# A change to a kernel

A Trainium2 kernel in raw Bass. Each change is traced through the code before it is run; then its result is given, and at the end why.

## The inputs

From the reference program:

~~~python
kernel_name = 'mk_prb_d1_jaxref_r4_7d77a6'
~~~

The reference program's inputs, by name, type and shape:

~~~text
L0_attn_queries: float32 [4, 1024, 256]
L0_attn_Wq: float32 [256, 1024]
L0_attn_Wkv: float32 [256, 2048]
L0_attn_Wout: float32 [1024, 256]
L0_attn_bout: float32 [256]
L0_ffn_w_gate: float32 [704, 256]
L0_ffn_w_up: float32 [704, 256]
L0_ffn_w_down: float32 [256, 704]
~~~

## The kernel

This version passes the check below. Parts that the changes do not touch are left out, as marked.

~~~python
from contextlib import ExitStack
import numpy as np
import concourse.bass as bass
from concourse import mybir
F32 = mybir.dt.float32
F32R = mybir.dt.float32r
I32 = mybir.dt.int32
ALU = mybir.AluOpType
ACT = mybir.ActivationFunctionType
AX = mybir.AxisListType
P = 128
BATCH, SEQ, D = 4, 1024, 256
HEADS, DH, ROT = 16, 64, 32
INNER = HEADS * DH
FF = 704
BLOCK16 = 16
TOK = BATCH * SEQ
TILES = TOK // P
DC = D // P
FT = -(-FF // P)
FPAD = FT * P
FH = FF // 2
PAIRS = INNER // P
STEPS = BATCH * PAIRS
QT = SEQ // P
WP = 2 * P
GRP = 4
GCOL = GRP * P
SCALE = DH ** -0.5
EPS = 1e-5
# ... lines 31 to 33 left out
HI, LO = 0, 1
PARTS = ((HI, HI), (LO, HI), (HI, LO))
class Chain:
    def __init__(self, eng, sem):
        self.eng, self.sem, self.base, self.n = eng, sem, 0, 0
    def turn(self, base):
        self.base, self.n = base, 0
    def mark(self, ins):
        ins.then_inc(self.sem, 1)
        self.n += 1
    def wait(self):
        self.eng.wait_ge(self.sem, self.base + self.n)
    def link(self, ins, beside=None):
        self.mark(ins)
        if beside:
            beside()
        self.wait()
# ... lines 51 to 54 left out
def scale_steps(v, src, tmp):
    nb = src.shape[1] // BLOCK16
    amax, scale, inv = (a[:, 0:nb] for a in tmp[0:3])
    return [
        lambda: v.tensor_reduce(amax, blocks(src), axis=AX.X, op=ALU.max, apply_absolute_value=True),
        lambda: v.tensor_scalar(scale, amax, 1.0 / 6.0, 1e-12, ALU.mult, ALU.max),
        lambda: v.tensor_scalar(inv, scale, TIE_DOWN, None, ALU.mult),
        lambda: v.reciprocal(inv, inv),
    ]
def block_scales(nc, chain, src, tmp, beside=()):
    for k, step in enumerate(scale_steps(nc.vector, src, tmp)):
        chain.link(step(), beside[k] if k < len(beside) else None)
def round_steps(v, m_v, src, dst, tmp):
    cols = src.shape[1]
    scale, inv = (a[:, 0:cols // BLOCK16] for a in tmp[1:3])
    y, m = (a[:, 0:cols] for a in tmp[3:5])
    return [
        lambda: v.tensor_tensor(blocks(y), blocks(src), spread(inv), ALU.mult),
        lambda: m_v.tensor_scalar(m.bitcast(I32), y.bitcast(I32), EXPONENT, None, ALU.bitwise_and),
        lambda: m_v.tensor_scalar(m, m, 1.0, ROUND_AT, ALU.max, ALU.mult),
        lambda: v.tensor_tensor(y, y, m, ALU.add),
        lambda: v.tensor_tensor(y, y, m, ALU.subtract),
        lambda: v.tensor_tensor(blocks(dst), blocks(y), spread(scale), ALU.mult),
    ]
def round_blocks(nc, chain, src, dst, tmp, beside=()):
    *steps, last = round_steps(nc.vector, nc.vector, src, dst, tmp)
    for k, step in enumerate(steps):
        chain.link(step(), beside[k] if k < len(beside) else None)
    return last()
SCALE_OPS = 4
X_OPS = SCALE_OPS + 2
H_OPS = SCALE_OPS + 3
def prepare_part(nc, sb, psum, sem, io, kept):
    w_in = sb("w_in", [P, 2, FT * D], F32)
    wd_in = sb("wd_in", [P, DC * FPAD], F32)
    wq8 = sb("wq8", [P, 2, FT * D], F32)
    wd8 = sb("wd8", [P, DC * FPAD], F32)
    y = sb("y", [P, FT * D], F32)
    m = sb("m", [P, FT * D], F32)
    amax = sb("amax", [P, FT * D // BLOCK16], F32)
# ... lines 95 to 131 stand in the diff
            yield src[:, 0:FF], [wgT[:, h, c, w, :] for h in (HI, LO)]
        else:
            k = min(4, FT - c)
            yield src[:, 0:k * D], [wdT[:, c * D:(c + k) * D]]
# ... lines 136 to 195 stand in the diff
            def low_parts(n):
                dve.wait_ge(high_out, n + 1)
                for src, dst in outputs(n, *units[n]):
                    last = nc.vector.tensor_tensor(dst[LO], src, dst[HI].bitcast(F32), ALU.subtract)
                last.then_inc(low_out, 1)
            def low_x(t):
# ... lines 202 to 246 stand in the diff
                act.wait_ge(turned, n + 1)
# ... lines 248 to 264 stand in the diff
                    act.wait_ge(xT_stored[t % 4], 16 * (t // 4))
                nc.scalar.activation(xT[t % 4][:, HI, :, :], xt_ps[t % 2][:, 0:D].rearrange("p (c n) -> p c n", c=DC),
                                     ACT.Copy).then_inc(t_high, 1)
            def copy_v(t, k):
                act.wait_ge(v_mult, 2 * t + k + 1)
# ... lines 270 to 299 stand in the diff
        def _(pe):
            def turn_x(t):
                pe.wait_ge(t_normed, t + 1)
# ... lines 303 to 309 stand in the diff
                for k in range(2):
                    if t:
                        pe.wait_ge(v_copied, 2 * t + k - 1)
                    i = 0
                    for xs, ws in PARTS:
                        for c in range(DC):
                            ins = nc.tensor.matmul(v_ps[k][:, :], xT[t % 4][:, xs, c, :],
                                                   wv[:, ws, c * INNER + k * 512:c * INNER + (k + 1) * 512],
                                                   start=i == 0, stop=i == 3 * DC - 1)
                            i += 1
                    ins.then_inc(v_mult, 1)
            def turn_w(n):
                kind, w, c = units[n]
                pe.wait_ge(quantised, w + 1 if kind == "gu" else 3)
# ... lines 324 to 327 left out
                dst = ps[n % 2]
                if kind == "gu":
                    for t in range(FT):
                        last = nc.tensor.transpose(dst[:, t * P:(t + 1) * P],
                                                   wq8[:, w, t * D + c * P:t * D + (c + 1) * P], ident[:, :])
                else:
                    for j in range(c, min(c + 4, FT)):
                        for o in range(DC):
                            at = (j - c) * D + o * P
                            last = nc.tensor.transpose(dst[:, at:at + P],
                                                       wd8[:, o * FPAD + j * P:o * FPAD + (j + 1) * P], ident[:, :])
                last.then_inc(turned, 1)
            pe.wait_ge(tables_in, 16)
            turn_x(0)
            turn_x(1)
            pe.wait_ge(wv_ready, 1)
            for t in range(TILES):
                if t + 2 < TILES:
                    turn_x(t + 2)
                project_v(t)
                for n in TURN_AT.get(t, ()):
                    turn_w(n)
            for n in range(4, len(units)):
# ... lines 351 to 363 stand in the diff
    hq = sb("hq", [P, FPAD], F32)
    hT = sb("hT", [P, FT, P], F32)
    res = sb("res", [P, 2, D], F32)
    turn = psum("turn", [P, 2 * 512], F32)
    x_ps = psum("x_ps", [P, 512], F32)
# ... lines 369 to 384 stand in the diff
    def ahead(g, k):
        return type(g) is not int or g + k < NG
    def h_tmp(t):
        return tmp[0], scales[:, t % 2, :], *tmp[2:]
    def x_parts(t):
        return xqT[:, t], x_ps[:, 0:2 * P].rearrange("p (c n) -> p c n", c=DC)
    with nc.Block() as block:
# ... lines 392 to 431 stand in the diff
                                            up_ps[:, :, 0:FH], ALU.mult).then_inc(h_done, 1)
                    dve.wait_ge(h_done, n + 1)
                    block_scales(nc, chain, h[:, :], h_tmp(t), later)
                    if not (type(n) is int and n == 0):
                        dve.wait_ge(hq_ready, n)
                    scaled, masked, bounded, summed, _, _ = round_steps(nc.vector, nc.vector, h[:, :], hq[:, 0:FF], h_tmp(t))
                    for step in (scaled, masked, bounded):
                        chain.link(step())
                    summed().then_inc(h_summed, 1)
# ... lines 441 to 473 stand in the diff
                rounded().then_inc(h_rounded, 1)
                if not (type(n) is int and n == 0):
                    pool.wait_ge(h_turned, n)
# ... lines 477 to 489 stand in the diff
            def high_x(n, t):
# ... lines 491 to 504 stand in the diff
                    act.wait_ge(res_stored[t % 2], 16 * (g * 2 + t // 2))
                nc.scalar.activation(res[:, t % 2, :], down_ps[:, 0:D], ACT.Copy).then_inc(res_ready, 1)
            def high_h(n):
                act.wait_ge(h_turned, n + 1)
                if not (type(n) is int and n == 0):
                    act.wait_ge(down_done, n)
                nc.scalar.activation(hT[:, :, :], turn[:, 0:FPAD].rearrange("p (c n) -> p c n", c=FT),
                                     ACT.Copy).then_inc(h_high, 1)
# ... lines 513 to 518 left out
            def group(g, u):
                for t in range(GRP):
                    n = g * GRP + t
                    if t + 1 < GRP or ahead(g, 1):
                        silu(n + 1)
                    if ahead(g, 1):
                        high_x(n + GRP, t)
                    if t >= 2:
                        copy_rest(g, t - 2)
                    elif not (type(n) is int and n < 2):
# ... lines 529 to 551 stand in the diff
                for w, ps in enumerate((gate_ps, up_ps)):
                    if not (type(n) is int and n == 0):
                        pe.wait_ge(h_done if w else silu_done, n)
                    for a in range(2):
                        k = 0
                        for xs, ws in PARTS:
                            for c in range(DC):
                                ins = nc.tensor.matmul(ps[:, a, 0:FH], xqT[:, t, xs, c, :],
                                                       wgT[:, ws, c, w, a * FH:(a + 1) * FH],
                                                       start=k == 0, stop=k == 3 * DC - 1)
                                k += 1
                ins.then_inc(gate_up, 1)
            def turn_h(n):
                pe.wait_ge(hq_ready, n + 1)
                for j in range(FT):
                    ins = nc.tensor.transpose(turn[:, j * P:(j + 1) * P], hq[:, j * P:(j + 1) * P], ident[:, :])
                ins.then_inc(h_turned, 1)
            def down(n):
                pe.wait_ge(h_high, n + 1)
                if not (type(n) is int and n == 0):
                    pe.wait_ge(res_ready, n)
                for j in range(FT):
                    ins = nc.tensor.matmul(down_ps[:, 0:D], hT[:, j, :], wdT[:, j * D:(j + 1) * D], start=j == 0, stop=j == FT - 1)
                ins.then_inc(down_done, 1)
            def group(g, u):
                for t in range(GRP):
                    n = g * GRP + t
# ... lines 579 to 612 stand in the diff
        table[name, s, k] = len(table)
    for s in range(-2, STEPS + 1):
        for r in range(ROUNDS):
            if r == 1 and 0 <= s - 1 < STEPS:
                job("sum", s - 1, 1)
            if r == 5 and 0 <= s < STEPS:
                job("sum", s, 0)
            if r == 0 and 0 <= s < STEPS:
                job("turn", s, 1)
# ... lines 622 to 632 left out
def attention_part(nc, sb, psum, sem, io, kept):
    ident = kept["ident"]
# ... lines 635 to 640 left out
    xT = sb("xT", [P, QT, 2, DC, P], F32R)
# ... lines 642 to 666 left out
    tables_in, cleared = sem("a_tables_in"), sem("cleared")
# ... lines 668 to 674 left out
    scored, exp_done, pv_done, added = sem("scored"), sem("exp_done"), sem("pv_done"), sem("added")
# ... lines 676 to 836 left out
            def normalise(half):
                b = half % 2
                dve.wait_ge(inv_spread[b], 32 * (half // 2 + 1))
                dve.wait_ge(o_copied, half + 1)
                if half >= 2:
                    dve.wait_ge(o_stored[b], 16 * (half // 2))
                nc.vector.tensor_tensor(o_norm[b][:, :], o_raw[b][:, :], inv_rows[b][:, :], ALU.mult).then_inc(normed, 1)
# ... lines 844 to 1024 left out
def output_part(nc, sb, psum, sem, io, kept):
    wo = kept["wo"]
# ... lines 1027 to 1029 left out
    x_in = [sb(f"out_x{i}", [P, GRP, D], F32) for i in range(2)]
# ... lines 1031 to 1044 left out
    with nc.Block() as block:
# ... lines 1046 to 1075 left out
            def step(b, u, first):
                act.wait_ge(o_loaded[u], 16 * (b + 1))
                if not first:
                    act.wait_ge(mult_done, GRP * (b * 2 + u - 1))
                for t in range(GRP):
                    nc.scalar.activation(o_hl[u][:, HI, :, t * P:(t + 1) * P], o_in[u][:, :, t * P:(t + 1) * P],
                                         ACT.Copy).then_inc(o_high, 1)
            turns(act, step)
        @block.gpsimd
        def _(pool):
            def step(b, u, first):
                pool.wait_ge(rest_loaded[u], 32 * (b + 1))
                n = b * 2 + u
                nc.gpsimd.tensor_tensor(x_in[u][:, :, :], x_in[u][:, :, :], bout[:, :].unsqueeze(1).to_broadcast([P, GRP, D]),
                                        ALU.add).then_inc(x_added, 1)
                pool.wait_ge(x_added, n + 1)
                nc.gpsimd.tensor_tensor(rest[u][:, :, :], rest[u][:, :, :], x_in[u][:, :, :], ALU.add).then_inc(rest_ready, 1)
# ... lines 1093 to 1095 left out
        def _(dve):
            def split(n, u):
                for t in range(GRP):
                    cols = slice(t * P, (t + 1) * P)
                    dve.wait_ge(o_high, n * GRP + t + 1)
                    nc.vector.tensor_tensor(o_hl[u][:, LO, :, cols], o_in[u][:, :, cols],
                                            o_hl[u][:, HI, :, cols].bitcast(F32), ALU.subtract).then_inc(o_low, 1)
            def sums(b, u, first):
# ... lines 1104 to 1106 left out
                for t in range(GRP):
                    dve.wait_ge(mult_done, (b * 2 + u) * GRP + t + 1)
                    nc.vector.tensor_tensor(out[u][:, t, :], ps[t][:, 0:D], rest[u][:, t, :], ALU.add).then_inc(out_ready, 1)
# ... lines 1110 to 1123 left out
        def _(pe):
            def step(b, u, first):
                for t in range(GRP):
                    pe.wait_ge(o_low, (b * 2 + u) * GRP + t + 1)
                    if not (first and u == 0):
                        pe.wait_ge(out_ready, (b * 2 + u - 1) * GRP + t + 1)
                    k = 0
                    for os, ws in PARTS:
                        for c in range(PAIRS):
                            ins = nc.tensor.matmul(ps[t][:, 0:D], o_hl[u][:, os, c, t * P:(t + 1) * P],
                                                   wo[:, ws, c * D:(c + 1) * D], start=k == 0, stop=k == 3 * PAIRS - 1)
                            k += 1
                    ins.then_inc(mult_done, 1)
            turns(pe, step)
def build(nc, io):
    with ExitStack() as whole:
        def keep(name, shape, dt):
            return whole.enter_context(nc.sbuf_tensor(name, shape, dt))
        def sem(name):
            return whole.enter_context(nc.semaphore(name))
        kept = {
# ... lines 1145 to 1147 left out
        def part(body):
            with ExitStack() as ctx:
                body(nc,
                     lambda name, shape, dt: ctx.enter_context(nc.sbuf_tensor(name, shape, dt)),
                     lambda name, shape, dt: ctx.enter_context(nc.psum_tensor(name, shape, dt)),
                     sem, io, kept)
        with ExitStack() as early:
            def hold(name, shape, dt):
                kept[name] = early.enter_context(nc.sbuf_tensor(name, shape, dt))
            hold("x_all", [P, TILES * D], F32)
            hold("mean", [P, TILES], F32)
            hold("rstd", [P, TILES], F32)
# ... lines 1160 to 1165 stand in the diff
        part(output_part)
def shape_constants():
    inv_freq = (np.float32(1.0) / np.float32(10000.0) ** (np.arange(0, ROT, 2, dtype=np.float32) / np.float32(ROT))).astype(np.float32)
    ang = np.arange(SEQ, dtype=np.float32)[:, None] * inv_freq[None, :]
    cos, sin = np.cos(ang), np.sin(ang)
    turn = np.zeros((P, 2, SEQ), np.float32)
    turn[:, 0] = 1.0
# ... lines 1173 to 1178 left out
def kernel(L0_attn_queries, L0_attn_Wq, L0_attn_Wkv, L0_attn_Wout, L0_attn_bout, L0_ffn_w_gate, L0_ffn_w_up, L0_ffn_w_down):
# ... lines 1180 to 1184 left out
    w_pairs = np.concatenate([by_pair(L0_attn_Wq), by_pair(wkv[:, :INNER])], -1)
# ... lines 1186 to 1198 left out
    io = {k[len("in_"):]: nc.dram_tensor(k, a.shape, F32, kind="ExternalInput").ap() for k, a in arrays.items()}
    io["out"] = nc.dram_tensor("out", (TILES, P, D), F32, kind="ExternalOutput").ap()
    io["wp_scratch"] = nc.dram_tensor("wp_scratch", (PAIRS, P, 2, DC * WP), F32).ap()
    io["xn_scratch"] = nc.dram_tensor("xn_scratch", (TILES, P, 2 * DC * P), F32).ap()
    io["v_scratch"] = nc.dram_tensor("v_scratch", (TILES, P, INNER), F32).ap()
    io["part_scratch"] = nc.dram_tensor("part_scratch", (TILES, P, D), F32).ap()
    io["o_scratch"] = nc.dram_tensor("o_scratch", (STEPS, P, SEQ), F32).ap()
    io["sum_scratch"] = nc.dram_tensor("sum_scratch", (2, 2, GCOL), F32).ap()
    io["inv_scratch"] = nc.dram_tensor("inv_scratch", (2, 2, GCOL), F32).ap()
# ... lines 1208 to 1210 left out
~~~

## The check

Each version is built for the chip and then run in the instruction-level simulator with its race detector on. The run must end, and the outputs must be finite and agree with the reference within bounds. A version can fail by a data race, a semaphore race, a deadlock, NaN or inf, wrong values, a read of memory that it has not written, or a refusal by the build. The simulator fills memory that was never written with NaN and refuses most reads of bytes that still belong to an earlier tile. The race detector takes semaphore waits and drains, with what follows from them, as order. Queue order serves between TensorE's matmuls and transposes, except in the row-tile case below; on another engine it does not order a compute instruction's write after an earlier compute instruction's read, whatever the distance. It also counts as data races, when nothing orders them, two engines on one PSUM bank and 32-partition quadrant, reads included; two matmuls from different row tiles of one tiling mode into one bank and quadrant; and two Pool instructions in which different Q7 cores both read or both write the same 16 partitions, the cores being counted from each operand's start partition. A wait on an engine's compute instruction covers its earlier compute instructions. Most reads of SBUF or PSUM bytes last written under another tensor's name are refused, padding included.

## Change 1, to the kernel above

~~~diff
--- before.py
+++ after.py
@@ -95,37 +95,44 @@
     scale = sb("scale", [P, FT * D // BLOCK16], F32)
     inv = sb("inv", [P, FT * D // BLOCK16], F32)
     tmp = (amax, scale, inv, y, m)
-    wp_in = sb("wp_in", [P, 2, DC * WP], F32)
-    wp_hl = sb("wp_hl", [P, 2, 2, DC * WP], F32R)
-    wo_in = sb("wo_in", [P, PAIRS * D], F32)
     wv_in = sb("wv_in", [P, DC * INNER], F32)
     wv = sb("wv", [P, 2, DC * INNER], F32R)
     stats = sb("stats", [P, TILES, 6], F32)
     ln = [sb(f"ln{i}", [P, TILES], F32) for i in range(5)]
-    xn = [sb(f"p_xn{i}", [P, D], F32) for i in range(2)]
-    xT = [sb(f"p_xT{i}", [P, 2, DC, P], F32R) for i in range(4)]
-    v_out = [sb(f"v_out{i}", [P, INNER], F32) for i in range(2)]
+    x_tmp = [tuple(sb(f"x_{name}{i}", [P, GRP * D // n], F32)
+                   for name, n in (("amax", BLOCK16), ("scale", BLOCK16), ("inv", BLOCK16), ("y", 1), ("m", 1))) for i in range(2)]
     ps = [psum(f"wps{i}", [P, 2 * 512], F32) for i in range(2)]
     xt_ps = [psum(f"xt_ps{i}", [P, 512], F32) for i in range(2)]
     v_ps = [psum(f"v_ps{i}", [P, 512], F32) for i in range(2)]
     tables_in, w_ff_in = sem("tables_in"), [sem(f"w_ff_in{i}") for i in range(3)]
-    x_in, wp_loaded = [sem(f"x_in{i}") for i in range(4)], [sem(f"wp_loaded{i}") for i in range(2)]
+    x_in = [sem(f"x_in{i}") for i in range(4)]
     pads, chain_s, quantised = sem("pads"), sem("w_chain"), sem("w_quantised")
     turned, high_out, low_out = sem("w_turned"), sem("w_high_out"), sem("w_low_out")
-    wp_high, wp_low, wp_stored = sem("wp_high"), sem("wp_low"), [sem(f"wp_stored{i}") for i in range(2)]
-    wo_loaded, wo_high, stats_done = sem("wo_loaded"), sem("wo_high"), sem("stats_done")
+    stats_done, x_steps, y_ready, x_chain = sem("stats_done"), sem("x_steps"), sem("y_ready"), sem("x_chain")
+    x_quantised = sem("x_quantised")
     wv_loaded, wv_high, wv_ready = sem("wv_in_loaded"), sem("wv_high"), sem("wv_ready")
     var_ready, sd_ready, ln_ready = sem("var_ready"), sem("sd_ready"), sem("ln_ready")
     t_normed, t_turned, t_high, t_low = sem("t_normed"), sem("t_turned"), sem("t_high"), sem("t_low")
-    xT_stored = [sem(f"xT_stored{i}") for i in range(4)]
-    v_mult, v_copied, v_stored = sem("v_mult"), sem("v_copied"), [sem(f"v_stored{i}") for i in range(2)]
+    v_mult, v_copied = sem("v_mult"), sem("v_copied")
+    xT, v_out, xT_stored, v_stored = kept["p_xT"], kept["v_out"], kept["xT_stored"], kept["v_stored"]
     wgT, wdT, x_all, mean, rstd = kept["wgT"], kept["wdT"], kept["x_all"], kept["mean"], kept["rstd"]
-    ident, wo = kept["ident"], kept["wo"]
+    ident = kept["ident"]
     units = [("gu", w, c) for w in range(2) for c in range(DC)] + [("down", 0, j) for j in range(0, FT, 4)]
     CHUNK = TILES // 4
-    TURN_AT = {11: (0, 1), 22: (2, 3)}
-    HIGH_AT = {12: (0, 1), 23: (2, 3)}
-    PAIR_AT = {1 + 3 * pr: pr for pr in range(PAIRS)}
+    TURN_AT = {14: (0, 1), 24: (2, 3)}
+    HIGH_AT = {15: (0, 1), 25: (2, 3)}
+    LOW_AT = {17: (0, 1), 27: (2, 3)}
+    FIRST = (0, 1)
+    REST = (1, 4)
+    def normed_at(t):
+        return (3 + 2 * t, 4 + 2 * t) if t < 5 else (t + 8,) if t + 8 < TILES else ()
+    def x_slots():
+        table = {t: [] for t in range(TILES)}
+        for g in range(TILES // GRP):
+            at = 4 * g - 2 if g else 0
+            for wait, steps in ((0, (0, 1)), (1 if g else 0, (2, 3)), (3 if g else 1, (4, 5))):
+                table[at + wait] += [(g, k) for k in steps]
+        return table
     def outputs(n, kind, w, c):
         src = ps[n % 2]
         if kind == "gu":
@@ -136,60 +143,52 @@
     with nc.Block() as block:
         @block.sync
         def _(sp):
-            def load_pair(pr):
-                sp.dma_start(wp_in[:, pr % 2, :], io["w_pairs"][pr]).then_inc(wp_loaded[pr % 2], 16)
             def store_xT(t):
                 sp.wait_ge(t_low, t + 1)
                 sp.dma_start(io["xn_scratch"][t], xT[t % 4][:, :, :, :].rearrange("p h c n -> p (h c n)").bitcast(F32)).then_inc(xT_stored[t % 4], 16)
             def store_v(t):
                 sp.wait_ge(v_copied, 2 * t + 2)
                 sp.dma_start(io["v_scratch"][t], v_out[t % 2][:, :]).then_inc(v_stored[t % 2], 16)
-            full = FF // P
-            sp.dma_start(ident[:, :], io["tables"][:, 0:P]).then_inc(tables_in, 16)
-            for k in range(4):
+            def load_chunk(k):
                 sp.dma_start(x_all[:, k * CHUNK * D:(k + 1) * CHUNK * D].rearrange("p (t d) -> p t d", d=D),
                              io["x"][k * CHUNK * P:(k + 1) * CHUNK * P, :].rearrange("(t p) d -> p t d", p=P)).then_inc(x_in[k], 16)
+            full = FF // P
+            load_chunk(0)
+            sp.dma_start(ident[:, :], io["tables"][:, 0:P]).then_inc(tables_in, 16)
             sp.dma_start(wv_in[:, :], io["wv"]).then_inc(wv_loaded, 16)
+            for k in range(1, 4):
+                load_chunk(k)
             for w, name in enumerate(("w_gate", "w_up")):
                 rows = w_in[:, w, :].rearrange("p (t k) -> p t k", k=D)
                 sp.dma_start(rows[:, 0:full, :],
                              io[name][0:full * P, :].rearrange("(t p) k -> p t k", p=P)).then_inc(w_ff_in[w], 16)
                 sp.dma_start(rows[0:FF - full * P, full, :], io[name][full * P:FF, :]).then_inc(w_ff_in[w], 16)
-            load_pair(0)
-            load_pair(1)
             sp.dma_start(wd_in[:, :].rearrange("p (o k) -> p o k", o=DC)[:, :, 0:FF],
                          io["w_down"].rearrange("(o p) k -> p o k", p=P)).then_inc(w_ff_in[2], 16)
-            sp.dma_start(wo_in[:, :].rearrange("p (c n) -> p c n", c=PAIRS),
-                         io["Wout"].rearrange("(c p) n -> p c n", p=P)).then_inc(wo_loaded, 16)
             for t in range(TILES):
                 store_xT(t)
                 if t:
                     store_v(t - 1)
-                if t - 1 in PAIR_AT:
-                    pr = PAIR_AT[t - 1]
-                    sp.wait_ge(wp_low, pr + 1)
-                    sp.dma_start(io["wp_scratch"][pr], wp_hl[:, pr % 2, :, :].bitcast(F32)).then_inc(wp_stored[pr % 2], 16)
-                    if pr + 2 < PAIRS:
-                        load_pair(pr + 2)
             store_v(TILES - 1)
-            for u in range(2):
-                sp.wait_ge(wp_stored[u], 16 * PAIRS // 2)
-                sp.wait_ge(v_stored[u], 16 * TILES // 2)
-            for u in range(4):
-                sp.wait_ge(xT_stored[u], 16 * TILES // 4)
         @block.gpsimd
         def _(pool):
             used, full = FF % P, FF // P
             nc.gpsimd.memset(w_in[used:P, :, full * D:FT * D], 0.0).then_inc(pads, 1)
             pool.wait_ge(pads, 1)
             nc.gpsimd.memset(wd_in[:, :].rearrange("p (o k) -> p o k", o=DC)[:, :, FF:FPAD], 0.0).then_inc(pads, 1)
-            for pr in range(PAIRS):
-                u = pr % 2
-                pool.wait_ge(wp_high, pr + 1)
-                nc.gpsimd.tensor_tensor(wp_hl[:, u, LO, :], wp_in[:, u, :], wp_hl[:, u, HI, :].bitcast(F32),
-                                        ALU.subtract).then_inc(wp_low, 1)
-            pool.wait_ge(wo_high, 1)
-            nc.gpsimd.tensor_tensor(wo[:, LO, :], wo_in[:, :], wo[:, HI, :].bitcast(F32), ALU.subtract)
+            chain = Chain(pool, x_chain)
+            def quantise(g):
+                group = x_all[:, g * GRP * D:(g + 1) * GRP * D]
+                scaled, _, _, added, rounded, last = round_steps(nc.gpsimd, nc.vector, group, group, x_tmp[g % 2])
+                pool.wait_ge(x_steps, X_OPS * g + SCALE_OPS)
+                scaled().then_inc(y_ready, 1)
+                pool.wait_ge(x_steps, X_OPS * (g + 1))
+                chain.link(added())
+                chain.link(rounded())
+                pool.wait_ge(t_turned, GRP * (g + 1))
+                last().then_inc(x_quantised, 1)
+            for g in range(TILES // GRP):
+                quantise(g)
         @block.vector
         def _(dve):
             chain = Chain(dve, chain_s)
@@ -202,45 +201,79 @@
                 dve.wait_ge(t_high, t + 1)
                 nc.vector.tensor_tensor(xT[t % 4][:, LO, :, :], xt_ps[t % 2][:, 0:D].rearrange("p (c n) -> p c n", c=DC),
                                         xT[t % 4][:, HI, :, :].bitcast(F32), ALU.subtract).then_inc(t_low, 1)
-            for k in range(4):
-                dve.wait_ge(x_in[k], 16)
-                for t in range(CHUNK * k, CHUNK * (k + 1)):
-                    nc.vector.bn_stats(stats[:, t, :], x_all[:, t * D:(t + 1) * D]).then_inc(stats_done, 1)
-            dve.wait_ge(stats_done, TILES)
-            v = nc.vector
-            even, odd = stats[:, :, 1], stats[:, :, 4]
-            total, diff, spread, var, root = (a[:, :] for a in ln)
-            chain.link(v.tensor_tensor(total, even, odd, ALU.add))
-            chain.link(v.tensor_scalar(mean[:, :], total, 0.5, None, ALU.mult))
-            chain.link(v.tensor_tensor(diff, even, odd, ALU.subtract))
-            chain.link(v.tensor_tensor(spread, stats[:, :, 2], stats[:, :, 5], ALU.add))
-            chain.link(v.scalar_tensor_tensor(out=diff, in0=diff, scalar=0.25, in1=diff, op0=ALU.mult, op1=ALU.mult))
-            chain.link(v.scalar_tensor_tensor(out=var, in0=spread, scalar=1.0 / D, in1=diff, op0=ALU.mult, op1=ALU.add))
-            v.tensor_scalar(var, var, EPS, None, ALU.add).then_inc(var_ready, 1)
+            def x_step(g, k):
+                if k == 0:
+                    dve.wait_ge(t_normed, GRP * (g + 1))
+                    if g >= 2:
+                        dve.wait_ge(x_quantised, g - 1)
+                else:
+                    dve.wait_ge(x_steps, X_OPS * g + k)
+                if k == SCALE_OPS:
+                    dve.wait_ge(y_ready, g + 1)
+                group, tmp = x_all[:, g * GRP * D:(g + 1) * GRP * D], x_tmp[g % 2]
+                steps = scale_steps(nc.vector, group, tmp) + round_steps(nc.gpsimd, nc.vector, group, group, tmp)[1:3]
+                steps[k]().then_inc(x_steps, 1)
+            def row_stats(chunks):
+                for k in chunks:
+                    dve.wait_ge(x_in[k], 16)
+                    for t in range(CHUNK * k, CHUNK * (k + 1)):
+                        nc.vector.bn_stats(stats[:, t, :], x_all[:, t * D:(t + 1) * D]).then_inc(stats_done, 1)
+            def variance(lo, hi):
+                v, at = nc.vector, slice(lo * CHUNK, hi * CHUNK)
+                dve.wait_ge(stats_done, CHUNK * hi)
+                even, odd = stats[:, at, 1], stats[:, at, 4]
+                total, diff, spread, var, root = (a[:, at] for a in ln)
+                chain.link(v.tensor_tensor(total, even, odd, ALU.add))
+                chain.link(v.tensor_scalar(mean[:, at], total, 0.5, None, ALU.mult))
+                chain.link(v.tensor_tensor(diff, even, odd, ALU.subtract))
+                chain.link(v.tensor_tensor(spread, stats[:, at, 2], stats[:, at, 5], ALU.add))
+                chain.link(v.scalar_tensor_tensor(out=diff, in0=diff, scalar=0.25, in1=diff, op0=ALU.mult, op1=ALU.mult))
+                chain.link(v.scalar_tensor_tensor(out=var, in0=spread, scalar=1.0 / D, in1=diff, op0=ALU.mult, op1=ALU.add))
+                v.tensor_scalar(var, var, EPS, None, ALU.add).then_inc(var_ready, 1)
+            def rstd_shift(n, lo, hi):
+                v, at = nc.vector, slice(lo * CHUNK, hi * CHUNK)
+                total, _, _, var, root = (a[:, at] for a in ln)
+                dve.wait_ge(sd_ready, n + 1)
+                chain.link(v.reciprocal(root, root))
+                chain.link(v.tensor_tensor(total, root, root, ALU.mult))
+                chain.link(v.scalar_tensor_tensor(out=total, in0=total, scalar=-0.5, in1=var, op0=ALU.mult, op1=ALU.mult))
+                chain.link(v.scalar_tensor_tensor(out=rstd[:, at], in0=total, scalar=1.5, in1=root, op0=ALU.add, op1=ALU.mult))
+                v.scalar_tensor_tensor(out=kept["shift"][:, at], in0=mean[:, at], scalar=-1.0, in1=rstd[:, at],
+                                       op0=ALU.mult, op1=ALU.mult).then_inc(ln_ready, 1)
+            def weight_links():
+                for w in range(3):
+                    src, dst = (w_in[:, w, :], wq8[:, w, :]) if w < 2 else (wd_in[:, :], wd8[:, :])
+                    dve.wait_ge(w_ff_in[w], 32 if w < 2 else 16)
+                    for step in scale_steps(nc.vector, src, tmp):
+                        chain.mark(step())
+                        yield
+                    *steps, last = round_steps(nc.vector, nc.vector, src, dst, tmp)
+                    for step in steps:
+                        chain.mark(step())
+                        yield
+                    last().then_inc(quantised, 1)
+            row_stats([0])
+            variance(*FIRST)
+            rstd_shift(0, *FIRST)
             dve.wait_ge(wv_high, 1)
-            v.tensor_tensor(wv[:, LO, :], wv_in[:, :], wv[:, HI, :].bitcast(F32), ALU.subtract).then_inc(wv_ready, 1)
-            dve.wait_ge(sd_ready, 1)
-            chain.link(v.reciprocal(root, root))
-            chain.link(v.tensor_tensor(total, root, root, ALU.mult))
-            chain.link(v.scalar_tensor_tensor(out=total, in0=total, scalar=-0.5, in1=var, op0=ALU.mult, op1=ALU.mult))
-            chain.link(v.scalar_tensor_tensor(out=rstd[:, :], in0=total, scalar=1.5, in1=root, op0=ALU.add, op1=ALU.mult))
-            v.scalar_tensor_tensor(out=kept["shift"][:, :], in0=mean[:, :], scalar=-1.0, in1=rstd[:, :],
-                                   op0=ALU.mult, op1=ALU.mult).then_inc(ln_ready, 1)
+            nc.vector.tensor_tensor(wv[:, LO, :], wv_in[:, :], wv[:, HI, :].bitcast(F32), ALU.subtract).then_inc(wv_ready, 1)
             low_x(0)
             low_x(1)
+            row_stats([1, 2, 3])
+            variance(*REST)
+            rstd_shift(1, *REST)
             dve.wait_ge(pads, 2)
-            LINKS = SCALE_OPS + 5
-            for w in range(3):
-                src, dst = (w_in[:, w, :], wq8[:, w, :]) if w < 2 else (wd_in[:, :], wd8[:, :])
-                dve.wait_ge(w_ff_in[w], 32 if w < 2 else 16)
-                beside = [lambda t=2 + LINKS * w + k: low_x(t) for k in range(LINKS)]
-                block_scales(nc, chain, src, tmp, beside[0:SCALE_OPS])
-                if w:
-                    low_parts(2 * w - 2)
-                    low_parts(2 * w - 1)
-                round_blocks(nc, chain, src, dst, tmp, beside[SCALE_OPS:]).then_inc(quantised, 1)
-            for t in range(2 + 3 * LINKS, TILES):
-                low_x(t)
+            weights, slots = weight_links(), x_slots()
+            for t in range(TILES):
+                if t + 2 < TILES:
+                    low_x(t + 2)
+                for g, k in slots[t]:
+                    x_step(g, k)
+                for n in LOW_AT.get(t, ()):
+                    low_parts(n)
+                if t:
+                    chain.wait()
+                next(weights, None)
         @block.scalar
         def _(act):
             def high_parts(n):
@@ -248,17 +281,11 @@
                 for src, dst in outputs(n, *units[n]):
                     last = nc.scalar.activation(dst[HI], src, ACT.Copy)
                 last.then_inc(high_out, 1)
-            def high_pair(pr):
-                u = pr % 2
-                act.wait_ge(wp_loaded[u], 16 * (pr // 2 + 1))
-                if pr >= 2:
-                    act.wait_ge(wp_stored[u], 16 * (pr // 2))
-                nc.scalar.activation(wp_hl[:, u, HI, :], wp_in[:, u, :], ACT.Copy).then_inc(wp_high, 1)
             def normalise(t):
-                if t >= 2:
-                    act.wait_ge(t_turned, t - 1)
-                nc.scalar.activation(xn[t % 2][:, :], x_all[:, t * D:(t + 1) * D], ACT.Identity,
-                                     bias=kept["shift"][:, t:t + 1], scale=rstd[:, t:t + 1]).then_inc(t_normed, 1)
+                if t == CHUNK:
+                    act.wait_ge(ln_ready, 2)
+                at = x_all[:, t * D:(t + 1) * D]
+                nc.scalar.activation(at, at, ACT.Identity, bias=kept["shift"][:, t:t + 1], scale=rstd[:, t:t + 1]).then_inc(t_normed, 1)
             def high_x(t):
                 act.wait_ge(t_turned, t + 1)
                 if t >= 4:
@@ -270,30 +297,31 @@
                 if k == 0 and t >= 2:
                     act.wait_ge(v_stored[t % 2], 16 * (t // 2))
                 nc.scalar.activation(v_out[t % 2][:, k * 512:(k + 1) * 512], v_ps[k][:, :], ACT.Copy).then_inc(v_copied, 1)
+            def root(n, lo, hi):
+                act.wait_ge(var_ready, n + 1)
+                at = slice(lo * CHUNK, hi * CHUNK)
+                nc.scalar.activation(ln[4][:, at], ln[3][:, at], ACT.Sqrt).then_inc(sd_ready, 1)
+            root(0, *FIRST)
             act.wait_ge(wv_loaded, 16)
             nc.scalar.activation(wv[:, HI, :], wv_in[:, :], ACT.Copy).then_inc(wv_high, 1)
-            act.wait_ge(var_ready, 1)
-            nc.scalar.activation(ln[4][:, :], ln[3][:, :], ACT.Sqrt).then_inc(sd_ready, 1)
             act.wait_ge(ln_ready, 1)
-            normalise(0)
-            normalise(1)
-            normalise(2)
+            for t in range(3):
+                normalise(t)
             high_x(0)
             high_x(1)
+            for t in range(3, CHUNK):
+                normalise(t)
+            root(1, *REST)
             for t in range(TILES):
-                if t + 3 < TILES:
-                    normalise(t + 3)
                 if t + 2 < TILES:
                     high_x(t + 2)
+                for n in normed_at(t):
+                    if n >= CHUNK:
+                        normalise(n)
                 copy_v(t, 0)
-                if t in PAIR_AT:
-                    high_pair(PAIR_AT[t])
                 copy_v(t, 1)
                 for n in HIGH_AT.get(t, ()):
                     high_parts(n)
-                if t == TILES - 5:
-                    act.wait_ge(wo_loaded, 16)
-                    nc.scalar.activation(wo[:, HI, :], wo_in[:, :], ACT.Copy).then_inc(wo_high, 1)
             for n in range(4, len(units)):
                 high_parts(n)
         @block.tensor
@@ -303,7 +331,7 @@
                 if t >= 2:
                     pe.wait_ge(t_low, t - 1)
                 for c in range(DC):
-                    ins = nc.tensor.transpose(xt_ps[t % 2][:, c * P:(c + 1) * P], xn[t % 2][:, c * P:(c + 1) * P], ident[:, :])
+                    ins = nc.tensor.transpose(xt_ps[t % 2][:, c * P:(c + 1) * P], x_all[:, t * D + c * P:t * D + (c + 1) * P], ident[:, :])
                 ins.then_inc(t_turned, 1)
             def project_v(t):
                 pe.wait_ge(t_low, t + 1)
@@ -351,13 +379,12 @@
                 turn_w(n)
 def ffn_part(nc, sb, psum, sem, io, kept):
     NG = TILES // GRP
-    xn = sb("xn", [P, 2, GRP * D], F32)
-    xq = sb("xq", [P, 2, GRP * D], F32)
     tmp = tuple(sb(f"f_{name}", [P, GRP * D // n], F32)
                 for name, n in (("amax", BLOCK16), ("scale", BLOCK16), ("inv", BLOCK16), ("y", 1), ("m", 1)))
     scales = sb("h_scales", [P, 2, FF // BLOCK16], F32)
-    xtmp = tuple(sb(f"x_{name}", [P, GRP * D // n], F32)
-                 for name, n in (("amax", BLOCK16), ("scale", BLOCK16), ("inv", BLOCK16), ("y", 1), ("m", 1)))
+    wp_in = sb("wp_in", [P, 2, DC * WP], F32)
+    wp_hl = sb("wp_hl", [P, 2, 2, DC * WP], F32R)
+    wo_in = sb("wo_in", [P, PAIRS * D], F32)
     xqT = sb("xqT", [P, GRP, 2, DC, P], F32R)
     sg = sb("sg", [P, FF], F32)
     h = sb("h", [P, FF], F32)
@@ -369,16 +396,18 @@
     gate_ps = psum("gate_ps", [P, 2, 512], F32)
     up_ps = psum("up_ps", [P, 2, 512], F32)
     down_ps = psum("down_ps", [P, 512], F32)
-    chain_s, pool_chain = sem("f_chain"), sem("f_pool_chain")
+    chain_s = sem("f_chain")
+    wp_loaded, wp_stored = [sem(f"wp_loaded{i}") for i in range(2)], [sem(f"wp_stored{i}") for i in range(2)]
+    wp_high, wp_low, wo_loaded, wo_high = sem("wp_high"), sem("wp_low"), sem("wo_loaded"), sem("wo_high")
     h_summed, h_rounded = sem("h_summed"), sem("h_rounded")
-    pad_zero, first_ready = sem("pad_zero"), sem("first_ready")
-    x_normed, x_steps, y_ready, group_ready = sem("x_normed"), sem("x_steps"), sem("y_ready"), sem("group_ready")
+    pad_zero = sem("pad_zero")
     x_turned, x_high, x_low = sem("x_turned"), sem("x_high"), sem("x_low")
     gate_up, silu_done, h_done, hq_ready = sem("gate_up"), sem("silu_done"), sem("h_done"), sem("hq_ready")
     h_turned, h_high, down_done = sem("h_turned"), sem("h_high"), sem("down_done")
     res_ready, res_stored = sem("res_ready"), [sem(f"res_stored{i}") for i in range(2)]
-    x_all, mean, rstd, ident = kept["x_all"], kept["mean"], kept["rstd"], kept["ident"]
-    wgT, wdT = kept["wgT"], kept["wdT"]
+    x_all, ident, wgT, wdT, wo = kept["x_all"], kept["ident"], kept["wgT"], kept["wdT"], kept["wo"]
+    HALF = PAIRS * D // 2
+    START = 3
     def groups(eng, group):
         for g in range(NG):
             group(g, g % 2)
@@ -392,40 +421,15 @@
         @block.vector
         def _(dve):
             chain = Chain(dve, chain_s)
-            def x_step(g, u, k):
-                if k == 0:
-                    dve.wait_ge(x_normed, g)
-                    if g >= 2:
-                        dve.wait_ge(group_ready, g - 1)
-                else:
-                    dve.wait_ge(x_steps, X_OPS * (g - 1) + k)
-                if k == SCALE_OPS:
-                    dve.wait_ge(y_ready, g)
-                steps = (scale_steps(nc.vector, xn[:, u, :], xtmp)
-                         + round_steps(nc.gpsimd, nc.vector, xn[:, u, :], xq[:, u, :], xtmp)[1:3])
-                steps[k]().then_inc(x_steps, 1)
-            def normalise(g, u, t):
-                at = g * GRP + t
-                ins = nc.vector.tensor_scalar(
-                    xn[:, u, t * D:(t + 1) * D], x_all[:, at * D:(at + 1) * D], mean[:, at:at + 1],
-                    rstd[:, at:at + 1], ALU.subtract, ALU.mult)
-                if t == GRP - 1 and g:
-                    ins.then_inc(x_normed, 1)
-                return ins
             def low_x(n, t):
                 dve.wait_ge(x_high, n + 1)
                 to, src = x_parts(t)
                 nc.vector.tensor_tensor(to[:, LO], src, to[:, HI].bitcast(F32), ALU.subtract).then_inc(x_low, 1)
             def group(g, u):
-                chain.turn(first_ops + g * GRP * H_OPS)
+                chain.turn(g * GRP * H_OPS)
                 for t in range(GRP):
                     n = g * GRP + t
-                    early = type(n) is int and n < 2
-                    later = []
-                    if t == 0 and ahead(g, 2):
-                        later = [lambda k=k: x_step(g + 2, u, k) for k in range(SCALE_OPS)]
-                    if t == 2 and ahead(g, 2):
-                        later = [lambda k=k: x_step(g + 2, u, k) for k in range(SCALE_OPS, X_OPS)]
+                    later = [lambda: low_x(START, START)] if n == 0 else []
                     dve.wait_ge(silu_done, n + 1)
                     nc.vector.tensor_tensor(h[:, :].rearrange("p (a n) -> p a n", a=2),
                                             sg[:, :].rearrange("p (a n) -> p a n", a=2),
@@ -441,33 +445,20 @@
                     if ahead(g, 1):
                         low_x(n + GRP, t)
             nc.vector.memset(hq[:, FF:FPAD], 0.0).then_inc(pad_zero, 1)
-            for t in range(GRP):
-                chain.mark(normalise(0, 0, t))
-            chain.wait()
-            block_scales(nc, chain, xn[:, 0, :], tmp)
-            round_blocks(nc, chain, xn[:, 0, :], xq[:, 0, :], tmp).then_inc(first_ready, 1)
-            first_ops = chain.n
-            for t in range(GRP):
-                normalise(1, 1, t)
-            for k in range(X_OPS):
-                x_step(1, 1, k)
-            for t in range(GRP):
+            for t in range(START):
                 low_x(t, t)
             groups(dve, group)
         @block.gpsimd
         def _(pool):
-            chain = Chain(pool, pool_chain)
-            def x_steps_of(g, u):
-                scaled, _, _, added, rounded, last = round_steps(nc.gpsimd, nc.vector, xn[:, u, :], xq[:, u, :], xtmp)
-                def scale():
-                    pool.wait_ge(x_steps, X_OPS * (g - 1) + SCALE_OPS)
-                    scaled().then_inc(y_ready, 1)
-                def add_and_subtract():
-                    chain.turn((g - 1) * 2)
-                    pool.wait_ge(x_steps, X_OPS * g)
-                    chain.link(added())
-                    chain.link(rounded())
-                return scale, add_and_subtract, lambda: last().then_inc(group_ready, 1)
+            def low_pair(pr):
+                u = pr % 2
+                pool.wait_ge(wp_high, pr + 1)
+                nc.gpsimd.tensor_tensor(wp_hl[:, u, LO, :], wp_in[:, u, :], wp_hl[:, u, HI, :].bitcast(F32),
+                                        ALU.subtract).then_inc(wp_low, 1)
+            def low_wo(k):
+                at = slice(k * HALF, (k + 1) * HALF)
+                pool.wait_ge(wo_high, k + 1)
+                nc.gpsimd.tensor_tensor(wo[:, LO, at], wo_in[:, at], wo[:, HI, at].bitcast(F32), ALU.subtract)
             def round_h(n, t):
                 *_, rounded, last = round_steps(nc.gpsimd, nc.vector, h[:, :], hq[:, 0:FF], h_tmp(t))
                 pool.wait_ge(h_summed, n + 1)
@@ -477,13 +468,12 @@
                 pool.wait_ge(h_rounded, n + 1)
                 last().then_inc(hq_ready, 1)
             def group(g, u):
-                x_work = x_steps_of(g + 2, u) if ahead(g, 2) else (None,) * 3
                 for t in range(GRP):
-                    if t and x_work[t - 1]:
-                        x_work[t - 1]()
                     round_h(g * GRP + t, t)
-            for work in x_steps_of(1, 1):
-                work()
+                    if t == 1:
+                        low_pair(g)
+                    if t == 3 and g in (1, 2):
+                        low_wo(g - 1)
             groups(pool, group)
         @block.scalar
         def _(act):
@@ -491,14 +481,17 @@
                 act.wait_ge(x_turned, n + 1)
                 to, src = x_parts(t)
                 nc.scalar.activation(to[:, HI], src, ACT.Copy).then_inc(x_high, 1)
-            def normalise(g, u):
-                act.wait_ge(x_turned, GRP * (g - 1))
-                act.wait_ge(group_ready, g - 1 if type(g) is int and g == 2 else g - 2)
-                for t in range(GRP):
-                    at = g * GRP + t
-                    ins = nc.scalar.activation(xn[:, u, t * D:(t + 1) * D], x_all[:, bass.ds(at * D, D)], ACT.Identity,
-                                               bias=kept["shift"][:, bass.ds(at, 1)], scale=rstd[:, bass.ds(at, 1)])
-                ins.then_inc(x_normed, 1)
+            def high_pair(pr):
+                u = pr % 2
+                act.wait_ge(wp_loaded[u], 16 * (pr // 2 + 1))
+                if pr >= 2:
+                    act.wait_ge(wp_stored[u], 16 * (pr // 2))
+                nc.scalar.activation(wp_hl[:, u, HI, :], wp_in[:, u, :], ACT.Copy).then_inc(wp_high, 1)
+            def high_wo(k):
+                if k == 0:
+                    act.wait_ge(wo_loaded, 16)
+                at = slice(k * HALF, (k + 1) * HALF)
+                nc.scalar.activation(wo[:, HI, at], wo_in[:, at], ACT.Copy).then_inc(wo_high, 1)
             def copy_rest(g, t):
                 act.wait_ge(down_done, g * GRP + t + 1)
                 if not (type(g) is int and g * GRP + t < 2):
@@ -529,23 +522,25 @@
                         copy_rest(g - 1, GRP + t - 2)
                     if not (type(n) is int and n == 0):
                         high_h(n - 1)
-                if ahead(g, 3):
-                    normalise(g + 3, 1 - u)
-            for t in range(GRP):
+                    if t == 0:
+                        high_pair(g)
+                    if t == 2 and g in (1, 2):
+                        high_wo(g - 1)
+            for t in range(START):
                 high_x(t, t)
-            normalise(2, 0)
             silu(0)
+            high_x(START, START)
             groups(act, group)
             copy_rest(NG - 1, GRP - 2)
             high_h(TILES - 1)
             copy_rest(NG - 1, GRP - 1)
         @block.tensor
         def _(pe):
-            def turn_x(n, u, t):
+            def turn_x(n):
                 if not (type(n) is int and n == 0):
                     pe.wait_ge(x_low, n)
                 for c in range(DC):
-                    ins = nc.tensor.transpose(x_ps[:, c * P:(c + 1) * P], xq[:, u, t * D + c * P:t * D + (c + 1) * P], ident[:, :])
+                    ins = nc.tensor.transpose(x_ps[:, c * P:(c + 1) * P], x_all[:, n * D + c * P:n * D + (c + 1) * P], ident[:, :])
                 ins.then_inc(x_turned, 1)
             def gate_and_up(n, t):
                 pe.wait_ge(x_low, n + 1)
@@ -579,34 +574,44 @@
                     if t + 1 < GRP or ahead(g, 1):
                         gate_and_up(n + 1, (t + 1) % GRP)
                     if ahead(g, 1):
-                        if t == 0:
-                            pe.wait_ge(group_ready, g + 1)
-                        turn_x(n + GRP, 1 - u, t)
+                        turn_x(n + GRP)
                     if not (type(n) is int and n < 2):
                         down(n - 2)
                     if not (type(n) is int and n == 0):
                         turn_h(n - 1)
+            for t in range(START):
+                turn_x(t)
+            gate_and_up(0, 0)
+            turn_x(START)
             pe.wait_ge(pad_zero, 1)
-            pe.wait_ge(first_ready, 1)
-            for t in range(GRP):
-                turn_x(t, 0, t)
-            gate_and_up(0, 0)
             groups(pe, group)
             down(TILES - 2)
             turn_h(TILES - 1)
             down(TILES - 1)
         @block.sync
         def _(sp):
-            def group(g):
-                for t in range(GRP):
-                    n = g * GRP + t
-                    sp.wait_ge(res_ready, n + 1)
-                    sp.dma_start(io["part_scratch"][bass.ds(n, 1)].rearrange("t p n -> p (t n)"),
-                                 res[:, t % 2, :]).then_inc(res_stored[t % 2], 16)
-            for g in range(NG):
-                group(g)
+            def load_pair(pr):
+                sp.dma_start(wp_in[:, pr % 2, :], io["w_pairs"][pr]).then_inc(wp_loaded[pr % 2], 16)
+            def store_pair(pr):
+                sp.wait_ge(wp_low, pr + 1)
+                sp.dma_start(io["wp_scratch"][pr], wp_hl[:, pr % 2, :, :].bitcast(F32)).then_inc(wp_stored[pr % 2], 16)
+            load_pair(0)
+            load_pair(1)
+            sp.dma_start(wo_in[:, :].rearrange("p (c n) -> p c n", c=PAIRS),
+                         io["Wout"].rearrange("(c p) n -> p c n", p=P)).then_inc(wo_loaded, 16)
+            for n in range(TILES):
+                sp.wait_ge(res_ready, n + 1)
+                sp.dma_start(io["part_scratch"][n], res[:, n % 2, :]).then_inc(res_stored[n % 2], 16)
+                if n % GRP == 2:
+                    store_pair(n // GRP)
+                    if n // GRP + 2 < PAIRS:
+                        load_pair(n // GRP + 2)
             for u in range(2):
                 sp.wait_ge(res_stored[u], 16 * TILES // 2)
+                sp.wait_ge(wp_stored[u], 16 * PAIRS // 2)
+                sp.wait_ge(kept["v_stored"][u], 16 * TILES // 2)
+            for u in range(4):
+                sp.wait_ge(kept["xT_stored"][u], 16 * TILES // 4)
 def misc_table():
     table = {}
     def job(name, s, k):
@@ -1160,6 +1165,10 @@
             hold("shift", [P, TILES], F32)
             hold("wgT", [P, 2, DC, 2, FF], F32R)
             hold("wdT", [P, FT * D], F32)
+            kept["p_xT"] = [early.enter_context(nc.sbuf_tensor(f"p_xT{i}", [P, 2, DC, P], F32R)) for i in range(4)]
+            kept["v_out"] = [early.enter_context(nc.sbuf_tensor(f"v_out{i}", [P, INNER], F32)) for i in range(2)]
+            kept["xT_stored"] = [sem(f"xT_stored{i}") for i in range(4)]
+            kept["v_stored"] = [sem(f"v_stored{i}") for i in range(2)]
             part(prepare_part)
             part(ffn_part)
         part(attention_part)
~~~

### Trace

1. The hunks, in order.
- Prepare allocations: `wp_in`, `wp_hl`, `wo_in` and `xn` go; `x_tmp[0..1]` arrives; `p_xT`, `v_out` and their store semaphores come from `kept`. New schedules are `normed_at`, `x_slots` and `LOW_AT`.
- Prepare sync: chunk 0 loads first; pair, `Wout` traffic and the closing waits go.
- Prepare Pool: `quantise(g)` replaces the pair and `wo` work.
- Prepare DVE: statistics in two parts, `x_step`, and `weight_links` as a generator.
- Prepare ACT and PE: normalise in place in `x_all`; transposes read `x_all`.
- FFN: x quantising goes; pair and `wo` splitting comes in; the prologue uses `START = 3`; `chain.turn` loses `first_ops`; sync takes the late waits.
- `build`: four `p_xT`, two `v_out` and six semaphores join `early`.

2. Space in prepare. Does it grow? Removed: `wp_in` 4096, `wp_hl` 8192, `wo_in` 8192, `xn` 2048 bytes per partition. Added: two sets of 3*256 + 2*4096 = 8960, so 17920. `p_xT` and `v_out` (8192 each) only move. 22528 goes against 17920, so prepare shrinks. FFN loses `xn`, `xq` and `xtmp` (25344) and gains 20480 plus the 16384 held in `early`; its own tensors come to about 52 KiB beside `early` at 76 KiB, far below the limit. PSUM declarations are unchanged at eight banks each.

3. Statistics. `variance(0, 1)` waits `stats_done` 8 and covers columns 0:8; `variance(1, 4)` waits 32 and covers 8:32. `var_ready` reaches 1, ACT's `root(0)` gives `sd_ready` 1, and `rstd_shift(0)` gives `ln_ready` 1. The second round gives 2 of each. Past the `stats_done` wait, every dependent DVE pair passes through `chain.link`, and the final `tensor_scalar(var, ...)` is covered by `var_ready` to `sd_ready`. Local `spread` lives inside `variance` only, so `round_steps` still sees the global function.

4. Can the start-up lock? ACT: `root(0)`, `wv` high, then normalise 0..2 and `high_x(0)`, `high_x(1)`. DVE: `rstd_shift(0)`, `wv` low after `wv_high`, `low_x(0)`, `low_x(1)`. PE has turned tiles 0 and 1 before it waits `wv_ready`. ACT then normalises 3..7 and waits `var_ready` 2, which DVE reaches after `low_x(1)` without needing ACT's loop. No cycle.

5. In-place normalise: may ACT overwrite rows that `bn_stats` still reads? Tiles 0..7 follow `ln_ready` 1, after DVE waited `stats_done` 8. Tile 8 has `if t == CHUNK: act.wait_ge(ln_ready, 2)`, after `stats_done` 32. The loop emits 8 at t=2, 9 and 10 at t=3, 11 and 12 at t=4, then 13 at t=5 up to 31 at t=23. Each tile comes once, in order, ahead of `turn_x(t + 2)`.

6. `x_slots`: g=0 takes slots 0, 0, 1; g=1 takes 2, 3, 5; g=2 takes 6, 7, 9; g=7 takes 26, 27, 29. The order is monotone in `6g + k`, so `x_steps` values match their waits. At g=2, t=6, `t_normed` 12 needs tile 11, from ACT trip 4; at g=7, t=26, tile 31 comes from ACT trip 23. Both precede what DVE's `low_x(t + 2)` already required.

7. Does quantising overwrite live data? Pool's `scaled` waits `x_steps` 6g+4, and DVE's mask waits `y_ready` g+1. `added` waits `x_steps` 6(g+1), followed by linked `rounded`. `last` writes `x_all` for the group; before it stands `pool.wait_ge(t_turned, GRP * (g + 1))`, so PE has read all four tiles. The DVE reduce and the Pool multiply that read the old group are ordered by the same waits. For `x_tmp[g % 2]`, step 0 of g>=2 waits `x_quantised` g-1, meaning group g-2 finished. Pool's next `scaled` follows that through `x_steps`.

8. Could Pool's `t_turned` wait lock DVE? For g=2, DVE at t=6 wants `x_quantised` 1, which needs `t_turned` 4, from PE trip 1. For g=7, at t=26, it wants 6, needing `t_turned` 24, from PE trip 21. Those trips are past.

9. Pool legality: `tensor_tensor` with SBUF operands only. The Trainium skill's GPSIMD page warns that Pool instructions do not order the cores against each other. The memset starting at partition 64 is closed by `pool.wait_ge(pads, 1)`, and everything after starts at partition 0. Clean.

10. `weight_links`: 9 yields per weight, 27 in all, with 32 calls. Call 10 (t=9) issues the first weight's `last` and then the next reduce; call 19 (t=18) the second; call 28 (t=27) the third, ending the generator. Is a previous step always waited? From t=1 on, `chain.wait()` precedes `next`. The reduce after `last` writes only `amax`, which `last` does not read; the following wait on the reduce covers `last` before `scale` and `y` are rewritten.

11. Weight turns: PE at 14 needs `quantised` 1 (DVE t=9), at 24 needs 2 (t=18), at the end needs 3 (t=27). ACT copies at 15 and 25; DVE low parts at 17 and 27. Lines 324 to 327, where the reuse of `ps` presumably waits, are left out; the low parts of units 0 and 1 precede PE trip 24, and those of 2 and 3 need nothing later than PE trip 27. Down units have no low half.

12. Waits that went with removed blocks: the `xT_stored` and `v_stored` closing waits now end the FFN sync stream, with totals 16*8 and 16*16. The source buffers stay in `early` until then, so late DMA reads meet no reuse, and attention starts after those waits. Inside prepare, `high_x` and `copy_v` keep their reuse waits.

13. FFN prologue: PE turns 0, 1, 2, each waiting `x_low` n, then `gate_and_up(0, 0)`, then `turn_x(3)` on `x_low` 3. ACT: `high_x` 0..2, `silu(0)`, `high_x(3)`. DVE: `low_x` 0..2; `low_x(3)` is hung beside the first scale step at n=0, waiting `x_high` 4. PE's `turn_x(4)` waits `x_low` 4. DVE at n=0 needs only `silu_done` 1, so no cycle; single-bank `x_ps` is rewritten only after its low pass. The chain makes 4 + 3 = 7 = `H_OPS` links per n, and the memset is outside it, so base `g * 28` fits.

14. Pairs in FFN: `high_pair(2)` at ACT n=8 waits `wp_loaded[0]` 32 and `wp_stored[0]` 16. SP issues both at n=2, after `res_ready` 3 and `wp_low` 1. ACT produced `res_ready` 3 at n=4, and Pool did `low_pair(0)` after `round_h(1)`. The reload of `wp_in` follows `wp_low`, so both readers are done. Last: g=7 stores at n=30; `wp_stored` totals 64 each. `wo` halves 0:1024 and 1024:2048 are split in groups 1 and 2, HI before LO through `wo_high`.

15. Values: groups 0 and 1 formerly used subtract-then-multiply on DVE; now they take ACT's `scale`/`bias` form, which later groups already used. An ulp may flip a rounding tie, a minor risk.

16. Forecast: nothing found. The riskiest access is Pool's in-place write into `x_all` under PE's transposes, closed by `pool.wait_ge(t_turned, GRP * (g + 1))`. Remaining doubt lies in left-out lines and rounding near ties. The version should pass.

Verdict before the run: it passes the check (chance of passing: 86 in 100).

### Result

The version passed the check. It also gave the right result on a Trainium2 chip.

## Why change 1 passed

A near version deadlocked:

~~~text
DeadlockException: Deadlock detected!
simulate(): machine quiescent with 14 timeline(s) still parked — deadlock:
  Core 0: DVE waits for an instruction of its own.
  The program has branches, so an instruction said to be still to come may never run.
  Core 0: DVE is stuck at I-382 (TensorScalarPtr, kernel.py:60): x_steps (Sem121) is 5 and must be >= 7. DVE I-382 (TensorScalarPtr, kernel.py:60) would add 1, but DVE is stuck at it; 42 more instructions would add to it.
[cut]
~~~

From that version to this one:

~~~diff
--- before.py
+++ after.py
@@ -131,5 +131,5 @@
         for g in range(TILES // GRP):
             at = 4 * g - 2 if g else 0
-            for wait, steps in ((0, (0, 1)), (1, (2, 3)), (3, (4, 5))):
+            for wait, steps in ((0, (0, 1)), (1 if g else 0, (2, 3)), (3 if g else 1, (4, 5))):
                 table[at + wait] += [(g, k) for k in steps]
         return table
~~~

The easiest place to break is the order in which DVE issues `x_step`. The semaphore `x_steps` is one running count: each step adds 1, and every step with k > 0 first runs `dve.wait_ge(x_steps, X_OPS * g + k)`. So the steps must be issued in the order of 6g + k; this rule comes from the code.

Group 1 starts at slot `4 * g - 2` = 2. The near version put group 0 in slots 0, 1 and 3, so (1, 0) and (1, 1) came at t=2, before (0, 4) and (0, 5) at t=3. After four steps of group 0, step (1, 0), which does not wait on `x_steps`, raised it to 5. Step (1, 1) then waited for 6 + 1 = 7. The missing two increments stood later in DVE's own stream.

The message agrees: "x_steps (Sem121) is 5 and must be >= 7", with DVE waiting for an instruction of its own. Of 48 increments, 5 are done, 1 is stuck and 42 remain, as printed. The `TensorScalarPtr` is likely the `scale` step, k = 1.

Here `(1 if g else 0, (2, 3)), (3 if g else 1, (4, 5))` gives group 0 slots 0, 0 and 1. Group 1 has 2, 3 and 5, group 2 has 6, 7 and 9, so the groups no longer overlap.

The trace in hindsight. The forecast was right. Step 6 decided it: it lists the slots 0, 0, 1 and 2, 3, 5 and closes the order as "monotone in `6g + k`". Step 16 instead ranked Pool's in-place write into `x_all`, closed by the `t_turned` wait, as the riskiest access.

Step 1 is false in saying that six semaphores join `early`: `sem` enters them in `whole`, and only the four `p_xT` and two `v_out` tensors are entered in `early`. Step 2 is off: "about 52 KiB" for the FFN tensors recounts to 51808 bytes, 50.6 KiB. Step 13 is false in "DVE at n=0 needs only `silu_done` 1": that trip also waits `h_done` 1, `x_high` 4 for the hung `low_x(3)` and `x_high` 5 for `low_x(4, 0)`. DVE's own multiply supplies `h_done`, and ACT, fed by PE's transposes, supplies the two `x_high` counts without a cycle.

Step 11 rested partly on left-out lines for the reuse of `ps`. The pass settles that doubt for the check, and the chip run settles step 15's doubt about rounding ties on the inputs run.

To carry over. When steps of several groups share one running semaphore and a table interleaves them on one in-order engine, list the first groups' slots by hand and check that the issue order matches the counts waited for. Look hardest at a first group whose start is special-cased.
